# A change to a kernel

A Trainium2 kernel in raw Bass. Each change is traced through the code before it is run; then its result is given, and at the end why.

## The inputs

From the reference program:

~~~python
kernel_name = 'mk_flamingo_gated_d1_seqx_r8_3669c9'
~~~

The reference program's inputs, by name, type and shape:

~~~text
x: float32 [32, 128, 128]
ctx_1024: float32 [32, 120, 128]
mask_SxS2_ik0: int32 [128, 120]
g_xattn: float32 [1]
g_ffn: float32 [1]
L0_xattn_Wq: float32 [128, 128]
L0_xattn_bq: float32 [128]
L0_xattn_Wk: float32 [128, 128]
L0_xattn_bk: float32 [128]
L0_xattn_Wv: float32 [128, 128]
L0_xattn_bv: float32 [128]
L0_xattn_Wo: float32 [128, 128]
L0_xattn_bo: float32 [128]
L0_ffn_gate_w: float32 [128, 8]
L0_ffn_gate_b: float32 [8]
L0_ffn_w1: float32 [8, 128, 512]
L0_ffn_b1: float32 [8, 512]
L0_ffn_w2: float32 [8, 512, 128]
L0_ffn_b2: float32 [8, 128]
~~~

## The kernel

This version passes the check below. Parts that the changes do not touch are left out, as marked.

~~~python
from contextlib import ExitStack
import concourse.bass as bass
from concourse import mybir
F32 = mybir.dt.float32
F32R = mybir.dt.float32r
I32 = mybir.dt.int32
U32 = mybir.dt.uint32
ALU = mybir.AluOpType
ACT = mybir.ActivationFunctionType
AX_X = mybir.AxisListType.X
B, LQ, D = 32, 128, 128
LK = 120
# ... lines 13 to 15 left out
GB = 4
NG = B // GB
HG = 4
NHG = NH // HG
NP = GB * NHG
TOK = GB * LQ
# ... lines 22 to 25 left out
EXTRAS = {0: (("V", 0), ("C", 1)), 1: (("K", 1), ("PROJ", -1)),
# ... lines 27 to 32 left out
TS = 256
TH = TS // 128
FULL = [(2 * n * TOK - NE * (TS - 1)) // TS for n in LAST[:-1]]
HS = 128
SINGLES = NE + 1
PAIRED = ((2 * NG * TOK + NE * (HS - 1)) // HS - SINGLES + 1) // 2
# ... lines 39 to 42 left out
CAP = NG * TOK
NJ = CAP // TS
ROWS = NE * CAP + NE * TS
W_B1 = FF + NC * D
W_B2 = W_B1 + NC
WROW = W_B2 + D
NW = 6
NZ = 6
ROUTE_1, ROUTE = 4, 17
R_COUNT = 10
R_POS = 13
NTAB = 12
ZW, Z_TOK, Z_EXP = D + 4, D, D + 1
NYO = 10
NDP = NYO + 6
TRASH = 2 + NDP * TS
# ... lines 59 to 67 stand in the diff
LEAD = TH + 1
OPENING = ((-2, (0, 1)), (-1, (2,)))
CA = NC // TH
PAIRS = 4
DRAIN_PAIRS = {32: 4, 33: 3, 34: 2, 35: 3, 36: 2, 37: 2}
NEVER = 10 ** 6
def tile_order():
    pairs = NTB[NB - 1]
    run = -(-pairs // ((SINGLES + 1) // 2))
    order, single = [(b, i) for b in range(NB - 1) for i in range(NTB[b])], 0
# ... lines 78 to 88 left out
HALF = [(n, r) for n in range(NT) for r in range(halves(n))]
NH2 = len(HALF)
HALF0 = [HALF.index((n, 0)) for n in range(NT)] + [NH2]
SUBS = 2 * (NH2 + TH)
# ... lines 93 to 111 left out
STEPS = [o[0] for o in OPENING] + list(range(SUBS // 2))
STEP = {i: m for m, i in enumerate(STEPS)}
def rows_in(i):
    if i < 0:
        return dict(OPENING)[i]
    return (i + LEAD,) if i + LEAD < NH2 else ()
# ... lines 118 to 123 left out
ZT_THROUGH = [sum(1 for i in STEPS[:m + 1] if rows_in(i)) for m in range(len(STEPS))]
YO_THROUGH = [sum(1 for i in STEPS[:m + 1] if rows_out(i) is not None) for m in range(len(STEPS))]
H_THROUGH = [sum(len(chunks(i)) for i in range(a + 1)) for a in range(NH2)]
def send_plan():
    plan, sent = {}, 0
    for i in range(NH2 + TH):
        most = (i % 4 == 1) if i in BESIDE else 1 if i <= max(BESIDE) else 1 + (i % 3 == 0)
        made = max(i - TH + 1, 0)
        n = made - sent if i == NH2 + TH - 1 else min(most, made - sent)
# ... lines 133 to 144 left out
    G, p = divmod(k, GB)
    found = []
    for one in EXTRAS[p]:
        F = G + one[1] if one else -1
# ... lines 149 to 155 left out
def riding(F):
    return ("RANK", F) not in ENTRY
# ... lines 158 to 162 left out
ENTRY = entry_order()
def rank_with(k):
    G, p = divmod(k + 1, GB)
    return G - 2 if p == 1 and 0 <= G - 2 < NG and riding(G - 2) else None
def at(group, per_group, k):
    return group * per_group + k
def wait(eng, sem, value):
    if value > 0:
        eng.wait_ge(sem, value)
def build(nc, x, ctx, mask, g_x, g_f, wq, bq, wk, bk, wv, bv, wo, bo, gate_w, gate_b, w1, b1, w2, b2,
          ident, sel, iota, hmask, out):
    with ExitStack() as es:
        def sb(name, shape, dt=F32):
            return es.enter_context(nc.sbuf_tensor(name, shape, dt))
        def ps(name):
            return es.enter_context(nc.psum_tensor(name, [128, 512], F32))
        def sem(name):
# ... lines 180 to 187 stand in the diff
        ctx_sb = sb("ctx_sb", [LK, B, D])
        I = sb("I", [128, 128])
        I_r = sb("I_r", [128, 128], F32R)
        iota_sb = sb("iota_sb", [128, NE])
        it_i = sb("it_i", [128, NIT], I32)
        it = sb("it", [128, NIT])
        tok_i = sb("tok_i", [128, B], I32)
        tokf = sb("tokf", [128, B])
        tri_i = sb("tri_i", [128, 128], I32)
        tri = sb("tri", [128, 128], F32R)
# ... lines 198 to 212 left out
        tf = sb("tf", [128, 1])
# ... lines 214 to 219 left out
        wv_sb = sb("wv_sb", [128, D])
        bv_sb = sb("bv_sb", [128, 1])
        bvb = sb("bvb", [128, 128])
        wo_sb = sb("wo_sb", [128, D])
        bo_sb = sb("bo_sb", [128, D])
# ... lines 225 to 227 left out
        b2t = sb("b2t", [NE, D])
# ... lines 229 to 236 left out
        z1 = sb("z1", [128, GB, D])
        z2 = sb("z2", [128, 2, GB, ZW])
        z1T = sb("z1T", [128, TOK])
        cT = sb("cT", [128, KEYS])
        Q = sb("Q", [128, 2, TOK])
# ... lines 242 to 247 left out
        PT = sb("PT", [LK, NPT, HG * LQ])
        orec = sb("orec", [128, LQ])
        OT = sb("OT", [128, 2, TOK])
        xb = sb("xb", [128, GB, D])
        z2T = sb("z2T", [128, TOK])
        gs = sb("gs", [128, GB, NE])
        tot = sb("tot", [128, NE])
        top = sb("top", [128, GB, 8])
        idx = sb("idx", [128, GB, 8], U32)
        idxf = sb("idxf", [128, GB, 2])
        diff = sb("diff", [128, GB])
# ... lines 259 to 265 stand in the diff
        pe8 = sb("pe8", [128, GB, NE])
        pm = sb("pm", [128, 2, GB, NE])
        posf = sb("posf", [128, NG, 2, GB])
        posu = sb("posu", [128, NG, 2, GB], U32)
        tcmp = sb("tcmp", [128, NE, NJ])
        nt8 = sb("nt8", [128, NE])
        all8 = sb("all8", [128, NE])
        g8 = sb("g8", [128, NE])
        st8 = sb("st8", [128, NE])
        left8 = sb("left8", [128, NE])
# ... lines 276 to 283 left out
        rowa = sb("rowa", [128, NTM])
        rowt = sb("rowt", [128, NTM])
        tab = sb("tab", [128, NPH, 2, NTM], I32)
        wbuf = sb("wbuf", [128, NW, WROW])
        zin = sb("zin", [128, NZ, TH, ZW])
        zT = sb("zT", [128, 2, TS])
        H = sb("H", [128, 2, NC, TS])
        yo = sb("yo", [128, NYO, TH, D])
        dpos = sb("dpos", [128, NDP, TH], U32)
        dsum = sb("dsum", [128, NDP, TH])
# ... lines 294 to 300 stand in the diff
        Eb = ps("E")
        Ob = ps("O")
        Ub = ps("U")
        in_begin = sem("in_begin")
        in_id = sem("in_id")
        in_wk = sem("in_wk")
        in_wq = sem("in_wq")
        in_b = sem("in_b")
        in_hm = sem("in_hm")
# ... lines 310 to 318 left out
        out_done = sem("out_done")
# ... lines 320 to 325 left out
        e_free = sem("e_free")
        s_ready = sem("s_ready")
        s_free = sem("s_free")
# ... lines 329 to 338 left out
        o_free = sem("o_free")
# ... lines 340 to 343 left out
        z2_done = sem("z2_done")
        b2p_ready = sem("b2p_ready")
        route_step = sem("route_step")
# ... lines 347 to 351 left out
        used_step = sem("used_step")
        scat = [sem(f"scat{r}") for r in range(2)]
        w_in = [sem(f"w_in{r}") for r in range(NW)]
        z_in = [sem(f"z_in{r}") for r in range(NZ)]
        zt_done = sem("zt_done")
        u_ready = sem("u_ready")
        h_done = sem("h_done")
        y_ready = sem("y_ready")
        yo_done = sem("yo_done")
# ... lines 361 to 372 stand in the diff
        N_WPK = 16 * (NE + 3)
        X_PARTS = ((GB, 2 * GB), (2 * GB, B))
        C_PARTS = ((0, GB), (GB, 2 * GB), (2 * GB, B))
        def group_x(G):
            return X[:, G * GB:(G + 1) * GB, :]
        def batch_x(G, i):
            return X[:, G * GB + i, :]
        def bank(*key):
            return Sb[ENTRY[key]] if ENTRY[key] < NHG else Eb
        def ranked(eng, F):
            if riding(F):
                eng.wait_ge(rank_read, sum(1 for f in range(F + 1) if riding(f)))
            else:
                freed(eng, "RANK", F)
        def ready(eng, *key):
            eng.wait_ge(e_ready, ENTRY[key] + 1)
        def freed(eng, *key):
            eng.wait_ge(e_free, ENTRY[key] + 1)
        def copied(eng, n):
            if n >= 0 and n % NHG >= 2:
                eng.wait_ge(pt_act, 2 * (n // NHG) + n % NHG - 1)
            elif n >= 0:
                eng.wait_ge(pt_dve, 2 * (n // NHG) + n % NHG + 1)
        def t_bank(n):
            return Ub if in_u(n) else Tb
        def u_bank(a):
            return Tb if late_u(a) else Ub
        def y_bank(m):
            return Sb[m % 2]
# ... lines 402 to 410 left out
        def h_part(q):
            return slice(q % 2 * HS, q % 2 * HS + HS)
        def fetched(c0, c1):
            u = c0 // UB
            if u < 3:
                room = yg[:, u, :]
            elif u < 6:
                room = Kb[:].rearrange("p a j k -> p (a j k)")[:, (u - 3) * UB * 2 * D:(u - 2) * UB * 2 * D]
            else:
                room = (Q, OT)[u - 6][:].rearrange("p a t -> p (a t)")
            return room.rearrange("p (i k d) -> p i k d", k=2, d=D)[:, c0 - u * UB:c1 - u * UB, :, :]
# ... lines 422 to 428 stand in the diff
            sp.dma_start(I[:], ident).then_inc(in_id, 16)
            b0, b1_ = C_PARTS[0]
            sp.dma_start(ctx_sb[:, b0:b1_, :], ctx[b0:b1_].rearrange("b k d -> k b d")).then_inc(in_ctx[0], 16)
            sp.dma_start(mask_i[:], mask).then_inc(in_mask, 16)
            sp.dma_start(wv_sb[:], wv).then_inc(in_wv, 16)
            for dst, src in ((gx, g_x), (gf, g_f), (bo_sb, bo), (bg_sb, gate_b), (iota_sb, iota)):
                sp.dma_start(dst[:], src.partition_broadcast(128)).then_inc(in_const, 16)
            for dst, src in ((wo_sb[:], wo), (bv_sb[:], bv), (wg_sb[:], gate_w), (b2_sb[:], b2)):
                sp.dma_start(dst, src).then_inc(in_const, 16)
            for r, (b0, b1_) in enumerate(X_PARTS):
                sp.dma_start(X[:, b0:b1_, :], x[b0:b1_].rearrange("b q d -> q b d")).then_inc(in_x[r], 16)
                c0, c1 = C_PARTS[r + 1]
                sp.dma_start(ctx_sb[:, c0:c1, :], ctx[c0:c1].rearrange("b k d -> k b d")).then_inc(in_ctx[r + 1], 16)
# ... lines 442 to 455 left out
            def load_w(n):
                ph, i = TILES[n]
                wait(sp, yo_done, HALF0[max(n - NW + 1, 0)])
# ... lines 459 to 462 left out
            def load_z(n):
# ... lines 464 to 468 left out
                if n >= NZ:
                    sp.wait_ge(zt_done, ZT_THROUGH[STEP_OF_ROWS[HALF0[n - NZ + 1] - 1]])
                row = sp.value_load(tab[0:1, ph, 0, i:i + 1], min_val=0, max_val=ROWS - UNIT[ph])
                sp.dma_start(zin[:, n % NZ, 0:halves(n), :], zs[bass.ds(row, UNIT[ph])].rearrange("(h p) d -> p h d", p=128)
                             ).then_inc(z_in[n % NZ], 16)
            def load_results(n):
                c0, c1 = LOADS[n]
                sp.dma_start(fetched(c0, c1).rearrange("p i k d -> p (i k) d"),
                             res[TRASH:].rearrange("(p c) d -> p c d", p=LQ)[:, 2 * c0:2 * c1, :]).then_inc(yg_in[n], 16)
# ... lines 478 to 505 stand in the diff
                while z_next < min(n + NZ, ahead) or w_next < min(n + NW, ahead):
                    if z_next < min(n + NZ, ahead):
                        load_z(z_next)
                        z_next += 1
# ... lines 510 to 528 stand in the diff
            for n in range(len(STORES)):
                result(n)
            sp.wait_ge(out_done, 16 * len(STORES))
        @block.tensor
        def _(pe):
            mm = nc.tensor.matmul
            def entry(*key):
                if ENTRY[key] >= len(FIRST):
                    pe.wait_ge(e_free, ENTRY[key])
                return bank(*key)
            def z_entry(G):
                a = entry("Z", G)
                pe.wait_ge(z1_done, G + 1)
                for i in range(GB):
                    last = nc.tensor.transpose(a[:, i * LQ:(i + 1) * LQ], z1[:, i, :], I[:])
                last.then_inc(e_ready, 1)
            def c_entry(G):
                a = entry("C", G)
                pe.wait_ge(in_ctx[min(G, 2)], 16)
                for i in range(GB):
                    last = nc.tensor.transpose(a[:, i * LK:(i + 1) * LK], ctx_sb[:, G * GB + i, :], I[0:LK, 0:LK])
                last.then_inc(e_ready, 1)
            def k_entry(G):
                a = entry("K", G)
                freed(pe, "C", G)
                mm(a[:, 0:KEYS], wk_sb[:].rearrange("p g r -> p (g r)"), cT[:], start=True, stop=True).then_inc(e_ready, 1)
            def q_entry(G):
                a = entry("Q", G)
                freed(pe, "Z", G)
                mm(a[:], wq_sb[:].rearrange("p g r -> p (g r)"), z1T[:], start=True, stop=True).then_inc(e_ready, 1)
            def v_entry(G):
                a = entry("V", G)
                freed(pe, "C", G)
                for i in range(GB):
                    last = mm(a[0:LK, i * D:(i + 1) * D], cT[:, i * LK:(i + 1) * LK], wv_sb[:], start=True, stop=True)
                last.then_inc(e_ready, 1)
            def add_mask(n):
                if n < NHG:
                    freed(pe, FIRST[n], 0)
                else:
                    pe.wait_ge(s_free, n - NHG + 1)
                mm(Sb[n % NHG][:, 0:HG * LK].rearrange("p (j k) -> p j k", j=HG), I_r[:],
                   mb_r[:].unsqueeze(1).broadcast_to((128, HG, LK)), start=True, stop=False)
            def scores(k):
                G, i = divmod(k, GB)
                if i == 0:
                    freed(pe, "Q", G)
                    pe.wait_ge(kb_done, G + 1)
                    pe.wait_ge(kb_first, 1)
                for g in range(NHG):
                    r = slice(32 * g, 32 * g + 32)
                    mm(Sb[g][:, 0:HG * LK].rearrange("p (j k) -> p j k", j=HG), Q[r, G % 2, i * LQ:(i + 1) * LQ],
                       Kb[r, G % 2, :, i * LK:(i + 1) * LK], start=False, stop=True,
                       tile_position=(32 * g, 0)).then_inc(s_ready, 1)
            def transposes(n):
                pe.wait_ge(s_free, n + 1)
                copied(pe, prior_t(n))
                for j in range(HG):
                    last = nc.tensor.transpose(t_bank(n)[0:LK, j * LQ:(j + 1) * LQ], P[:, n % 4, j, :], I[:])
                last.then_inc(t_ready, 1)
            def values(k):
# ... lines 590 to 592 left out
                if i == 0:
                    freed(pe, "V", G)
                pe.wait_ge(o_free, k + 1)
                for g in range(NHG):
                    for j in range(HG):
                        mm(Ob[32 * j:32 * j + 32, 0:LQ], Vm[:, G % 2, i * HG + j, 32 * g:32 * g + 32],
                           PT[:, (NHG * k + g) % NPT, j * LQ:(j + 1) * LQ],
                           start=(g == 0), stop=(g == NHG - 1), tile_position=(0, 32 * j))
            def sums(k):
                for g in range(NHG):
                    for j in range(HG):
                        last = mm(Ob[32 * j:32 * j + 32, LQ:2 * LQ], oneV[:, g, :],
                                  PT[:, (NHG * k + g) % NPT, j * LQ:(j + 1) * LQ],
                                  start=(g == 0), stop=(g == NHG - 1), tile_position=(0, 32 * j))
                F = rank_with(k)
                if F is not None:
                    last = ranks(F, Ob[:, 2 * LQ:512])
                last.then_inc(pv_done, 1)
            def proj_entry(G):
                a = entry("PROJ", G)
                pe.wait_ge(o_free, at(G, GB, GB) + 1)
                for i in range(GB):
                    last = mm(a[:, i * D:(i + 1) * D], OT[:, G % 2, i * LQ:(i + 1) * LQ], wo_sb[:], start=True, stop=True)
                last.then_inc(e_ready, 1)
            def z2_entry(F):
                a = entry("Z2", F)
                pe.wait_ge(z2_done, F + 1)
                for i in range(GB):
                    last = nc.tensor.transpose(a[:, i * LQ:(i + 1) * LQ], z2[:, F % 2, i, 0:D], I[:])
                last.then_inc(e_ready, 1)
            def gate_entry(F):
                a = entry("GATE", F)
                freed(pe, "Z2", F)
                for i in range(GB):
                    last = mm(a[:, i * NE:(i + 1) * NE], z2T[:, i * LQ:(i + 1) * LQ], wg_sb[:], start=True, stop=True)
                last.then_inc(e_ready, 1)
            def ranks(F, a):
                c0 = F * GB
                pe.wait_ge(route_step, at(F, ROUTE, R_COUNT))
                mm(a[:, 0:GB * NE], tri[:], Mh[:].rearrange("p i e -> p (i e)"), start=True, stop=False)
                last = mm(a[:, 0:GB * NE], ones[:], CU[:, c0:c0 + GB, :].rearrange("p i e -> p (i e)"), start=False,
                          stop=True)
                if F + 1 in LAST:
                    last = mm(a[:, GB * NE:(GB + 1) * NE], ones[:], CU[:, c0 + GB, :], start=True, stop=True)
# ... lines 637 to 640 left out
            entries = {"Z": z_entry, "C": c_entry, "K": k_entry, "Q": q_entry, "V": v_entry, "PROJ": proj_entry,
                       "Z2": z2_entry, "GATE": gate_entry, "RANK": rank_entry}
            def first_product(a):
                n, r = HALF[a]
                pe.wait_ge(w_in[n % NW], 16 * (n // NW + 1))
                pe.wait_ge(zt_done, ZT_THROUGH[STEP_OF_ROWS[HALF0[n + 1] - 1]])
                if a >= 2:
                    pe.wait_ge(h_done, H_THROUGH[a - 2])
                elif late_u(a):
# ... lines 650 to 654 left out
                for c, h in enumerate(chunks(a)):
                    last = mm(u_bank(a)[:, c * w:(c + 1) * w], wbuf[:, n % NW, h * 128:(h + 1) * 128],
                              rows, start=True, stop=True)
                last.then_inc(u_ready, 1)
            def y_step(i):
                m = STEP[i]
                y = y_bank(m)
                if m >= 2:
                    wait(pe, yo_done, YO_THROUGH[m - 2])
                    wait(pe, zt_done, ZT_THROUGH[m - 2])
                else:
                    pe.wait_ge(s_free, NHG * (B - 1) + m + 1)
                q = rows_out(i)
                if q is not None:
                    n = HALF[q][0]
                    pe.wait_ge(h_done, H_THROUGH[HALF0[n + 1] - 1])
                    for c in range(NC):
                        last = mm(y[:, 2 * 128:3 * 128], H[:, q // 2 % 2, c, h_part(q)],
                                  wbuf[:, n % NW, FF + c * D:FF + (c + 1) * D], start=(c == 0), stop=(c == NC - 1))
                for q in rows_in(i):
                    n, h = HALF[q]
                    c0 = 3 if i != OPENING[0][0] else 2 + q % 2
                    pe.wait_ge(z_in[n % NZ], 16 * (n // NZ + 1))
                    last = nc.tensor.transpose(y[:, c0 * 128:(c0 + 1) * 128], zin[:, n % NZ, h, 0:D], I[:])
                last.then_inc(y_ready, 1)
            def pair(keys):
                for j in keys:
# ... lines 682 to 684 left out
                    elif i < NH2:
                        first_product(i)
            def round_(k):
# ... lines 688 to 703 left out
                if k == 0:
                    pe.wait_ge(prep_dve, 16)
                    pe.wait_ge(b2t_done, 1)
                    mm(Ob[:, 0:D], bvb[:], wo_sb[:], start=True, stop=True).then_inc(bvo_ready, 1)
# ... lines 708 to 718 left out
            add_mask(0)
            add_mask(1)
            q_entry(0)
            add_mask(2)
            add_mask(3)
            scores(0)
            pe.wait_ge(in_wv, 16)
            v_entry(0)
            pe.wait_ge(in_const, N_CONST)
            nc.tensor.transpose(Ob[0:NE, D:2 * D], b2_sb[:], I[:]).then_inc(b2p_ready, 1)
# ... lines 729 to 734 stand in the diff
                act.wait_ge(max_done, n + 1)
                wait(act, t_ready, n - 3)
                a = Sb[n % NHG]
                for j in range(HG):
                    ins = nc.scalar.activation(P[:, n % 4, j, :], a[:, j * LK:(j + 1) * LK], ACT.Exp,
                                               bias=nmax[:, n % 4, j:j + 1])
                ins.then_inc(s_free, 1)
            def copy_pt(n):
                act.wait_ge(t_ready, n + 1)
                wait(act, pv_done, n // NHG - 1)
                nc.scalar.copy(PT[:, n % NPT, :], t_bank(n)[0:LK, :]).then_inc(pt_act, 1)
            def evict(name, G):
                key = (name, G)
                a = bank(*key)
                if name == "Z":
                    ready(act, *key)
                    nc.scalar.copy(z1T[:], a[:]).then_inc(e_free, 1)
                elif name == "V":
# ... lines 753 to 755 left out
                    nc.scalar.copy(Vm[:, G % 2, :, :].rearrange("p b (g c) -> p (b g) c", g=NHG)[:, :, 0:DK],
                                   a[0:LK, :].rearrange("p (h d) -> p h d", d=DK)).then_inc(e_free, 1)
                elif name == "C":
                    ready(act, *key)
                    nc.scalar.copy(cT[:], a[:, 0:KEYS]).then_inc(e_free, 1)
                elif name == "K":
                    ready(act, *key)
                    wait(act, kb_done, G)
                    nc.scalar.activation(Kt[:], a[:, 0:KEYS], ACT.Identity, bias=bkn[:, 0:1]).then_inc(e_free, 1)
                elif name == "Z2":
                    ready(act, *key)
                    nc.scalar.copy(z2T[:], a[:]).then_inc(e_free, 1)
                elif name == "Q":
                    ready(act, *key)
                    nc.scalar.activation(Q[:, G % 2, :], a[:], ACT.Identity, bias=bqn[:, 0:1]).then_inc(e_free, 1)
            def hidden(a):
# ... lines 772 to 777 left out
                for c, h in enumerate(chunks(a)):
                    half = H[:, a // 2 % 2, h, :] if halves(n) == TH else H[:, a // 2 % 2, h, h_part(a)]
                    nc.scalar.activation(half, u_bank(a)[:, c * w:(c + 1) * w], ACT.Relu,
                                         bias=wbuf[:, n % NW, W_B1 + h:W_B1 + h + 1]).then_inc(h_done, 1)
            def pair(keys):
                for j in keys:
                    if j % 2 == 0 and j // 2 < NH2:
                        hidden(j // 2)
            def round_(k):
# ... lines 787 to 796 left out
                if k == 0:
# ... lines 798 to 800 left out
                    nc.scalar.activation(tf[:], gf[:], ACT.Tanh).then_inc(tanh_done, 1)
                    act.wait_ge(b2p_ready, 1)
                    nc.scalar.copy(b2t[:], Ob[0:NE, D:2 * D]).then_inc(b2t_done, 1)
# ... lines 804 to 815 left out
                if p == 0 and 0 <= G - 2 < NG:
                    act.wait_ge(route_step, at(G - 2, ROUTE, ROUTE_1))
                    nc.scalar.activation(ediff[:], diff[:], ACT.Exp).then_inc(ediff_done, 1)
            act.dma_start(wk_sb[:], wk[:, :, 0:32]).then_inc(in_wk, 16)
            act.dma_start(wq_sb[:], wq[:, :, 0:32]).then_inc(in_wq, 16)
            act.dma_start(bk_raw[:], bk).then_inc(in_b, 16)
            act.dma_start(bq_raw[:], bq).then_inc(in_b, 16)
            act.dma_start(hm[:], hmask).then_inc(in_hm, 16)
            evict("C", 0)
            evict("Z", 0)
            act.wait_ge(prep_dve, 3)
            evict("K", 0)
            evict("Q", 0)
# ... lines 829 to 835 stand in the diff
                    second = fetched(c, c + 1)[:, 0, 1, :]
                    ins = nc.scalar.activation(second, second, ACT.Copy, scale=weight(c, 1))
                ins.then_inc(weighed, 1)
        @block.gpsimd
        def _(pool):
            def rstd(mv, r, done, G):
                nc.gpsimd.tensor_tensor(r[:, 0, :], mv[:, :, 1], eps4[:], ALU.add).then_inc(done, 1)
                pool.wait_ge(done, at(G, 2, 1))
                nc.gpsimd.tensor_tensor(r[:, 1, :], r[:, 0, :], mhalf4[:], ALU.pow).then_inc(done, 1)
            def normalise(dst, G, mv, r, done, r_done, batches=range(GB)):
                pool.wait_ge(r_done, at(G, 2, 2))
                for i in batches:
                    ins = nc.gpsimd.tensor_scalar(dst[:, i, :], batch_x(G, i), mv[:, i, 0:1], r[:, 1, i:i + 1],
                                                  ALU.subtract, ALU.mult)
                if batches[-1] == GB - 1:
                    ins.then_inc(done, 1)
            def masked_keys(G, heads):
                if heads[0] == 0:
                    freed(pool, "K", G)
                    if G >= 2:
                        pool.wait_ge(s_ready, NP * (G - 1))
                for j in heads:
                    ins = nc.gpsimd.tensor_scalar(Kb[:, G % 2, j, :], Kt[:], hm[:, j:j + 1], None, ALU.mult)
                if heads[-1] == HG - 1:
                    ins.then_inc(kb_done, 1)
            def residual_base(G):
                if G >= 1:
                    freed(pool, "PROJ", G - 1)
                nc.gpsimd.tensor_tensor(xb[:], group_x(G), bo_sb[:].unsqueeze(1).broadcast_to((128, GB, D)),
                                        ALU.add).then_inc(xb_done, 1)
# ... lines 866 to 868 left out
            def scatter(F, part, parts):
                if part == 0:
                    if F == 0:
                        pool.wait_ge(zs_clear, 16)
                    pool.wait_ge(z2_done, F + 1)
                    pool.wait_ge(route_step, at(F, ROUTE, R_POS))
# ... lines 875 to 881 left out
            def scatter_out(i):
# ... lines 883 to 886 left out
                pool.wait_ge(yo_done, q + 1)
# ... lines 888 to 893 left out
            def drain(i):
# ... lines 895 to 898 left out
                if i == ROOT_AT:
                    pool.wait_ge(ln2_step, at(NG - 1, 2, 2))
# ... lines 901 to 909 left out
            def rows(F):
                if 0 <= F < NG:
                    pool.wait_ge(ln2_step, at(F, 2, 2))
# ... lines 913 to 915 left out
                    normalise(z2[:, F % 2, :, 0:D], F, mv2[:], rstd2[:], z2_done, rstd2_done)
            def round_(k):
# ... lines 918 to 928 left out
                elif p == 1 and k < B:
# ... lines 930 to 935 left out
                elif p == 2 and k < B:
                    rows(G - 1)
                    keys(G + 1, 2)
                elif p == 3 and k < B:
# ... lines 940 to 944 left out
                    if G + 2 < NG:
                        pool.wait_ge(ln1_step, at(G + 2, 2, 2))
                        rstd(mv1[:, G + 2], rstd1[:, G + 2], rstd1_done, G + 2)
                else:
                    if k == B:
                        behind_sums(k)
                        for n in range(2, GB):
                            half(G - 3, n)
            nc.gpsimd.memset(eps4[:], EPS)
# ... lines 954 to 960 stand in the diff
            nc.gpsimd.memset(z2[:, :, :, D:ZW], 0.0)
            nc.gpsimd.memset(oneV[:], 0.0).then_inc(const_done, 1)
            pool.wait_ge(const_done, 2)
            for g in range(NHG):
                ins = nc.gpsimd.memset(oneV[:, g, DK * g:DK * g + DK], 1.0)
            ins.then_inc(const_done, 1)
            pool.wait_ge(ln1_step, at(0, 2, 2))
            rstd(mv1[:, 0], rstd1[:, 0], rstd1_done, 0)
            pool.wait_ge(z1_done, 1)
            nc.gpsimd.memset(Vm[:, 1, :, :], 0.0).then_inc(const_done, 1)
            nc.gpsimd.memset(zero[:], 0.0).then_inc(prep_pool, 1)
            freed(pool, "K", 0)
            pool.wait_ge(in_hm, 16)
            nc.gpsimd.tensor_scalar(Kb[:, 0, 0, :], Kt[:], hm[:, 0:1], None, ALU.mult).then_inc(kb_done, 1)
            pool.wait_ge(ln1_step, at(1, 2, 2))
# ... lines 976 to 979 left out
            pool.wait_ge(o_free, 1)
            for k in range(B + 1):
                round_(k)
            for i in range(NH2 + TH):
                drain(i)
        @block.vector
        def _(dve):
# ... lines 987 to 989 left out
            def stats(stat, mv, G, step):
                wait(dve, step, at(G, 2, 0))
# ... lines 992 to 994 left out
                dve.wait_ge(step, at(G, 2, 1))
# ... lines 996 to 999 left out
            def row_max(n):
                dve.wait_ge(s_ready, n + 1)
                if n >= 4:
                    dve.wait_ge(s_free, n - 3)
                v.tensor_reduce(nmax[:, n % 4, :], Sb[n % NHG][:, 0:HG * LK].rearrange("p (j k) -> p j k", j=HG),
# ... lines 1005 to 1009 left out
            def slots(F, a):
                ins = v.tensor_tensor(pe8[:], a[:, 0:GB * NE].rearrange("p (i e) -> p i e", i=GB),
                                      ebase[:].unsqueeze(1).broadcast_to((128, GB, NE)), ALU.add)
                if F + 1 in LAST:
                    ins = v.tensor_scalar(tot[:], a[:, GB * NE:(GB + 1) * NE],
                                          float(-HS if F + 1 == NG else 1 - TS), None, ALU.add)
                return ins
            def unload(k):
                dve.wait_ge(pv_done, k + 1)
                G, i = divmod(k, GB)
                v.reciprocal(orec[:], Ob[:, LQ:2 * LQ]).then_inc(orec_done, 1)
                F = rank_with(k)
                if F is not None:
                    slots(F, Ob[:, 2 * LQ:512]).then_inc(rank_read, 1)
                dve.wait_ge(orec_done, k + 1)
                if i == 0 and G >= 2:
                    ready(dve, "PROJ", G - 2)
                v.tensor_tensor(OT[:, G % 2, i * LQ:(i + 1) * LQ], Ob[:, 0:LQ], orec[:], ALU.mult).then_inc(o_free, 1)
            def residual(G):
                ready(dve, "PROJ", G)
                dve.wait_ge(xb_done, G + 1)
                v.tensor_tensor(group_x(G), bank("PROJ", G)[:].rearrange("p (i d) -> p i d", i=GB), xb[:],
                                ALU.add).then_inc(e_free, 1)
            def route(F, part):
                count = [(0, 0, ROUTE_1, R_COUNT, R_COUNT, R_POS)[part]]
                def then(ins, needed=True):
                    count[0] += 1
                    ins.then_inc(route_step, 1)
                    if needed:
                        dve.wait_ge(route_step, at(F, ROUTE, count[0]))
                if part == 0:
                    ready(dve, "GATE", F)
                    v.tensor_tensor(gs[:], bank("GATE", F)[:, 0:GB * NE].rearrange("p (i e) -> p i e", i=GB),
                                    bg_sb[:].unsqueeze(1).broadcast_to((128, GB, NE)),
                                    ALU.add).then_inc(e_free, 1)
                elif part == 1:
                    freed(dve, "GATE", F)
# ... lines 1047 to 1049 left out
                    then(ins)
# ... lines 1051 to 1053 left out
                    then(ins)
                    then(v.tensor_tensor(diff[:], top[:, :, 1], top[:, :, 0], ALU.subtract), False)
                    then(v.tensor_copy(idxf[:], idx[:, :, 0:2]))
                    assert count[0] == ROUTE_1
                elif part == 2:
                    dve.wait_ge(route_step, at(F, ROUTE, ROUTE_1))
                    c0 = F * GB
                    for k in range(2):
                        ins = v.tensor_tensor(hot[:, F, k, :, :], iota_sb[:].unsqueeze(1).broadcast_to((128, GB, NE)),
                                              idxf[:, :, k].unsqueeze(2).broadcast_to((128, GB, NE)), ALU.is_equal)
                    then(ins)
                    then(v.tensor_tensor(Mh[:], hot[:, F, 0, :, :], hot[:, F, 1, :, :], ALU.add))
                    for i in range(GB):
                        then(v.tensor_tensor(CU[:, c0 + i + 1, :], CU[:, c0 + i, :].bitcast(F32),
                                             Mh[:, i, :].bitcast(F32), ALU.add))
                    assert count[0] == R_COUNT
                elif part == 3:
                    ready(dve, "RANK", F)
                    slots(F, bank("RANK", F)).then_inc(e_free, 1)
                elif part == 4:
                    ranked(dve, F)
                    then(v.tensor_tensor(pm[:], hot[:, F, :, :, :], pe8[:].unsqueeze(1).broadcast_to((128, 2, GB, NE)), ALU.mult))
                    then(v.tensor_reduce(posf[:, F, :, :], pm[:], AX_X, ALU.add))
                    dve.wait_ge(z2_done, F + 1)
                    v.tensor_copy(z2[:, F % 2, :, Z_TOK], tokf[:, F * GB:(F + 1) * GB])
                    v.tensor_copy(z2[:, F % 2, :, Z_EXP], idxf[:, :, 0])
                    then(v.tensor_copy(posu[:, F, :, :], posf[:, F, :, :]), False)
                    assert count[0] == R_POS
                else:
# ... lines 1083 to 1090 stand in the diff
                count = [(0, 1, 5, 9, NTAB)[part]]
                def then(ins, needed=True):
                    count[0] += 1
                    ins.then_inc(table_step, 1)
                    if needed:
                        dve.wait_ge(table_step, NTAB * b + count[0])
                if part == 0:
                    if b < NB:
                        ranked(dve, LAST[b] - 1)
                        v.tensor_tensor(tcmp[:], jt[:].unsqueeze(1).broadcast_to((128, NE, NJ)),
# ... lines 1101 to 1103 left out
                        then(v.tensor_reduce(all8[:], tcmp[:], AX_X, ALU.add))
                    else:
                        v.scalar_tensor_tensor(odd8[:], all8[:], float(TS), tot[:], ALU.mult, ALU.subtract).then_inc(tot_read, 1)
# ... lines 1107 to 1109 left out
                        then(v.scalar_tensor_tensor(all8[:], all8[:], 2.0, odd8[:], ALU.mult, ALU.add))
                elif part == 1:
                    then(v.tensor_tensor(nt8[:], all8[:], used[:, 0:NE], ALU.subtract), False)
                    then(v.tensor_tensor(g8[:], all8[:], used[:, 1:NE + 1], ALU.subtract))
                    then(v.tensor_tensor(tend[:], upto[:], nt8[:].unsqueeze(1).broadcast_to((128, NE, NE)), ALU.mult))
                    then(v.tensor_reduce(end8[:], tend[:], AX_X, ALU.add))
                    assert count[0] == 5
                elif part == 2:
                    then(v.tensor_tensor(icmp[:, 0:nt, :], end8[:].unsqueeze(1).broadcast_to((128, nt, NE)),
                                         it[:, 0:nt].unsqueeze(2).broadcast_to((128, nt, NE)), ALU.is_le))
                    then(v.tensor_tensor(imul[:, 0:nt, :], icmp[:, 0:nt, :], g8[:].unsqueeze(1).broadcast_to((128, nt, NE)),
                                         ALU.mult), False)
                    then(v.tensor_reduce(exf[:, b, 0:nt], icmp[:, 0:nt, :], AX_X, ALU.add))
                    then(v.tensor_reduce(stf[:, 0:nt], imul[:, 0:nt, :], AX_X, ALU.add))
                    assert count[0] == 9
                elif part == 3:
                    then(v.scalar_tensor_tensor(rowa[:, 0:nt], exf[:, b, 0:nt], float(CAP // UNIT[b]), it[:, 0:nt], ALU.mult, ALU.add))
                    v.tensor_scalar(tab[:, b, 1, 0:nt], exf[:, b, 0:nt], float(NE - 1), None, ALU.min)
                    then(v.scalar_tensor_tensor(rowt[:, 0:nt], rowa[:, 0:nt], first[:, b:b + 1], stf[:, 0:nt], ALU.add,
                                                ALU.subtract))
                    then(v.tensor_scalar(tab[:, b, 0, 0:nt], rowt[:, 0:nt], float(UNIT[b]), float(ROWS - UNIT[b]), ALU.mult,
                                         ALU.min), False)
                    assert count[0] == NTAB
                else:
# ... lines 1134 to 1137 left out
                    kept(v.tensor_scalar(left8[:], st8[:], -1.0, float(nt), ALU.mult, ALU.add), 2)
                    kept(v.scalar_tensor_tensor(left8[:], left8[:], 0.0, nt8[:], ALU.max, ALU.min), 3)
                    kept(v.tensor_tensor(used[:, 0:NE], used[:, 0:NE], left8[:], ALU.add), 4)
                    if b < NB - 1:
                        kept(v.tensor_scalar(first[:, b + 1:b + 2], used[:, 0:1], 1.0, None, ALU.add), 5)
                    else:
                        kept(v.tensor_scalar(used[:, 0:NE], used[:, 0:NE], float(TH), None, ALU.mult), 5)
                        kept(v.tensor_scalar(first[:, NB:NB + 1], used[:, 0:1], float(TH), None, ALU.add), 6)
            def y_step(i):
# ... lines 1147 to 1150 left out
                if rows:
                    n, h = HALF[rows[-1]]
                    hs = halves(n)
                    if rows[0] == HALF0[n]:
                        b, c = TILES[n]
                        v.scalar_tensor_tensor(dsum[:, n % NDP, 0:hs], zin[:, n % NZ, 0:hs, Z_EXP], exf[:, b, c:c + 1],
                                               zin[:, n % NZ, 0:hs, Z_TOK], ALU.not_equal, ALU.add).then_inc(dsum_done, 1)
# ... lines 1158 to 1166 left out
                    ins.then_inc(zt_done, 1)
                q = rows_out(i)
                if q is not None:
                    n, h = HALF[q]
                    wait(dve, y_out[n % NYO], sent(n % NYO, n))
                    v.tensor_tensor(yo[:, n % NYO, h, :], y[:, 2 * 128:3 * 128], wbuf[:, n % NW, W_B2:WROW],
                                    ALU.add).then_inc(yo_done, 1)
            def step(keys):
                for j in keys:
                    if j % 2:
                        y_step(j // 2)
                        if j // 2 in BEHIND:
# ... lines 1179 to 1191 stand in the diff
                ins.then_inc(prep_dve, 1)
                if needed:
                    dve.wait_ge(prep_dve, done[0])
            def round_(k):
                ks = PLAN.get(k, [])
                G, p = divmod(k, GB)
                first, second = entries_of(k)
                if k < B:
                    for g in range(NHG):
                        row_max(NHG * k + g)
                if k == 0:
                    dve.wait_ge(in_const, N_CONST)
                    dve.wait_ge(tanh_done, 2)
                    made(v.tensor_scalar(wo_sb[:], wo_sb[:], tx[:, 0:1], None, ALU.mult), False)
                    made(v.tensor_scalar(bo_sb[:], bo_sb[:], tx[:, 0:1], None, ALU.mult), False)
                    made(v.tensor_scalar(bvb[:], one_f[:], bv_sb[:, 0:1], None, ALU.mult), False)
# ... lines 1208 to 1214 left out
                if k == 0:
                    dve.wait_ge(bvo_ready, 1)
                    v.scalar_tensor_tensor(bo_sb[:], Ob[:, 0:D], mtmp[:, 3:4], bo_sb[:], ALU.mult, ALU.add).then_inc(o_free, 1)
# ... lines 1218 to 1220 left out
                if k == B + 2:
                    dve.wait_ge(rstd2_done, 2 * NG)
                    dve.wait_ge(scat[(NG - 1) % 2], 16 * 2 * GB * ((NG - 1) // 2))
                    for i in range(GB):
                        ins = v.tensor_scalar(z2[:, (NG - 1) % 2, i, 0:D], batch_x(NG - 1, i), mv2[:, i, 0:1],
                                              rstd2[:, 1, i:i + 1], ALU.subtract, ALU.mult)
                    ins.then_inc(z2_done, 1)
# ... lines 1228 to 1238 left out
                if p == 1 and 0 <= G - 1 < NG:
                    freed(dve, "PROJ", G - 1)
# ... lines 1241 to 1262 left out
            taken = {"PROJ": residual,
# ... lines 1264 to 1268 left out
            made(v.tensor_copy(I_r[:], I[:]), False)
            dve.wait_ge(in_wq, 16)
            made(v.tensor_scalar(wq_sb[:], wq_sb[:], isq, None, ALU.mult), False)
            dve.wait_ge(in_b, 32)
            for g in range(NHG):
                r = slice(32 * g, 32 * g + 32)
                v.tensor_scalar(bqn[r, :], bq_raw[r, g:g + 1], isq, None, ALU.mult)
# ... lines 1276 to 1278 left out
            for i in range(GB):
                ins = v.tensor_scalar(z1[:, i, :], batch_x(0, i), mv1[:, 0, i, 0:1], rstd1[:, 0, 1, i:i + 1], ALU.subtract, ALU.mult)
            ins.then_inc(z1_done, 1)
            dve.wait_ge(in_mask, 16)
            made(v.tensor_scalar(mbias[:], mask_i[:], 0.0, MASKED, ALU.is_equal, ALU.mult))
            made(v.tensor_copy(mb_r[:], mbias[:]), False)
            freed(dve, "K", 0)
            dve.wait_ge(in_hm, 16)
            for j in range(1, HG):
                ins = v.tensor_scalar(Kb[:, 0, j, :], Kt[:], hm[:, j:j + 1], None, ALU.mult)
# ... lines 1289 to 1292 left out
            made(v.tensor_tensor(mtmp[:, 3:4], mtmp[:, 1:2], mtmp[:, 2:3], ALU.mult), False)
            dve.wait_ge(prep_pool, 3)
            v.memset(one_f[:], 1.0)
            v.tensor_copy(tokf[:], tok_i[:])
            v.tensor_copy(own[:].rearrange("p n h -> p (n h)"), own_i[:])
            made(v.tensor_copy(it[:], it_i[:]))
            made(v.tensor_copy(ones[:], one_f[:]), False)
            made(v.tensor_scalar(tri[:], tri_i[:], 0.0, None, ALU.is_gt), False)
            v.memset(first[:], 1.0)
            v.memset(used[:], 0.0)
            v.tensor_scalar(ebase[:], it[:, 0:NE], float(CAP), float(TS), ALU.mult, ALU.add)
            v.tensor_scalar(jt[:], it[:, 0:NJ], float(TS), None, ALU.mult)
            made(v.tensor_tensor(upto[:], it[:, 0:NE].unsqueeze(1).broadcast_to((128, NE, NE)),
                                 it[:, 0:NE].unsqueeze(2).broadcast_to((128, NE, NE)), ALU.is_le))
# ... lines 1307 to 1314 stand in the diff
           L0_xattn_Wv, L0_xattn_bv, L0_xattn_Wo, L0_xattn_bo, L0_ffn_gate_w, L0_ffn_gate_b, L0_ffn_w1,
           L0_ffn_b1, L0_ffn_w2, L0_ffn_b2):
    import numpy as np
    import concourse.bacc as bacc
    from concourse.bass_utils import run_bass_kernel_spmd
    r = np.arange(128)
    rows = np.stack([(4 * (r // 8 % 4) + g) * DK + r % DK for g in range(NHG)])
    def stacked(w):
        return np.ascontiguousarray(np.transpose(np.asarray(w)[rows], (2, 0, 1)))
    def stacked_bias(b):
# ... lines 1325 to 1331 left out
    arrays = {
# ... lines 1333 to 1335 left out
        "wv": c(a(L0_xattn_Wv).T), "bv": c(a(L0_xattn_bv).reshape(D, 1)),
# ... lines 1337 to 1340 left out
        "ident": np.eye(128, dtype=np.float32), "sel": sel, "iota": np.arange(NE, dtype=np.float32),
# ... lines 1342 to 1345 left out
    for name, v in arrays.items():
        named[f"in_{name}"] = v
        args.append(nc.dram_tensor(f"in_{name}", v.shape, mybir.dt.from_np(v.dtype), kind="ExternalInput").ap())
    out = nc.dram_tensor("out_0", (B, LQ, D), F32, kind="ExternalOutput").ap()
# ... lines 1350 to 1352 left out
~~~

## The check

Each version is built for the chip and then run in the instruction-level simulator with its race detector on. The run must end, and the outputs must be finite and agree with the reference within bounds. A version can fail by a data race, a semaphore race, a deadlock, NaN or inf, wrong values, a read of memory that it has not written, or a refusal by the build. The simulator fills memory that was never written with NaN and refuses most reads of bytes that still belong to an earlier tile.

## Change 1, to the kernel above

~~~diff
--- before.py
+++ after.py
@@ -59,9 +59,9 @@
 UB = GB
 NU = B // UB
 SU = 2
+NSB = 8
 LOADS = [(0, SU), (SU, UB)] + [(UB * u, UB * u + UB) for u in range(1, NU)]
 STORES = [(UB * u, UB * u + UB) for u in range(NU - 1)] + [(B - UB, B - SU), (B - SU, B)]
-BACK = 4
 NPT = 8
 ZROW = 8 * ZW
 NIT = 48
@@ -180,8 +180,6 @@
             return es.enter_context(nc.semaphore(name))
         zs = nc.dram_tensor("zs", [ROWS, ZW], F32, kind="Internal").ap()
         res = nc.dram_tensor("res", [TRASH + 2 * B * LQ, D], F32, kind="Internal").ap()
-        xd = nc.dram_tensor("xd", [B * LQ, D], F32, kind="Internal").ap()
-        pwd = nc.dram_tensor("pwd", [B * LQ, 2], F32, kind="Internal").ap()
         wpk = nc.dram_tensor("wpk", [NE, 128, WROW], F32, kind="Internal").ap()
         b2d = nc.dram_tensor("b2d", [NE, D], F32, kind="Internal").ap()
         X = sb("X", [128, B, D])
@@ -259,7 +257,7 @@
         ediff = sb("ediff", [128, GB])
         esum = sb("esum", [128, GB])
         prec = sb("prec", [128, GB])
-        pw = sb("pw", [128, NG, GB, 2])
+        pw = sb("pw", [128, NG, 2, GB])
         hot = sb("hot", [128, NG, 2, GB, NE])
         Mh = sb("Mh", [128, GB, NE], F32R)
         CU = sb("CU", [128, B + 1, NE], F32R)
@@ -294,7 +292,6 @@
         own_i = sb("own_i", [128, NDP * TH], I32)
         own = sb("own", [128, NDP, TH])
         yg = sb("yg", [128, 3, UB * 2 * D])
-        pwt = sb("pwt", [128, B, 2])
         spare = sb("spare", [128, 1])
         Sb = [ps(f"S{g}") for g in range(NHG)]
         Tb = ps("T")
@@ -361,12 +358,8 @@
         dsum_done = sem("dsum_done")
         y_out = [sem(f"y_out{r}") for r in range(NYO)]
         yg_in = [sem(f"yg_in{r}") for r in range(len(LOADS))]
-        comb_first = sem("comb_first")
+        summed = sem("summed")
         weighed = sem("weighed")
-        xd_done = sem("xd_done")
-        x_back = sem("x_back")
-        pwd_done = sem("pwd_done")
-        pwt_in = sem("pwt_in")
         comb_done = sem("comb_done")
         block = es.enter_context(nc.Block())
         N_CONST = 16 * 9
@@ -422,7 +415,9 @@
         def loaded(eng, c):
             eng.wait_ge(yg_in[next(n for n, (c0, c1) in enumerate(LOADS) if c0 <= c < c1)], 16)
         def weight(c, k):
-            return pwt[:, c, k:k + 1]
+            return pw[:, c // GB, k, c % GB:c % GB + 1]
+        def sum_bank(c):
+            return (Sb[2], Sb[3], Eb, Ob, Ub, Tb, Sb[0], Sb[1])[c // SU % NSB]
         @block.sync
         def _(sp):
             sp.dma_start(X[:, 0:GB, :], x[0:GB].rearrange("b q d -> q b d")).then_inc(in_begin, 16)
@@ -478,28 +473,8 @@
             def result(n):
                 c0, c1 = STORES[n]
                 sp.wait_ge(comb_done, c1 // SU)
-                sp.dma_start(out.rearrange("b q d -> (b q) d").rearrange("(p c) d -> p c d", p=128)[:, c0:c1, :],
-                             X[:, c0:c1, :]).then_inc(out_done, 16)
-            def keep_x(G):
-                freed(sp, "PROJ", G)
-                sp.dma_start(xd[G * TOK:(G + 1) * TOK].rearrange("(b q) d -> q b d", q=LQ), group_x(G)).then_inc(xd_done, 16)
-            def keep_pw(G):
-                sp.wait_ge(route_step, at(G, ROUTE, ROUTE))
-                sp.dma_start(pwd[G * TOK:(G + 1) * TOK].rearrange("(b q) k -> q b k", q=LQ), pw[:, G, :, :]).then_inc(pwd_done, 16)
-            def load_x(n):
-                if n == 0:
-                    sp.wait_ge(z2_done, NG)
-                    sp.wait_ge(xd_done, 16 * NG)
-                c = slice(n * B // BACK, (n + 1) * B // BACK)
-                sp.dma_start(X[:, c, :], xd.rearrange("(p c) d -> p c d", p=128)[:, c, :]).then_inc(x_back, 16)
-            def load_pw():
-                sp.wait_ge(pwd_done, 16 * NG)
-                sp.dma_start(pwt[:], pwd.rearrange("(p c) k -> p c k", p=128)).then_inc(pwt_in, 16)
+                sp.dma_start(out[c0:c1].rearrange("b q d -> q b d"), X[:, c0:c1, :]).then_inc(out_done, 16)
             sp.wait_ge(wpk_done, N_WPK)
-            for G in range(NG - 2):
-                keep_x(G)
-                if G < NG - 3:
-                    keep_pw(G)
             w_next = z_next = 0
             for n in range(NT):
                 ahead = FULL[-1] if ROUND_OF.get(2 * HALF0[n + 1] - 1, NEVER) <= GB * (NG + 1) + 1 else NT
@@ -510,19 +485,6 @@
                     if w_next < min(n + NW, ahead):
                         load_w(w_next)
                         w_next += 1
-                if n == 0:
-                    keep_x(NG - 2)
-                    keep_pw(NG - 3)
-                elif n == 1:
-                    keep_x(NG - 1)
-                elif n == 5:
-                    keep_pw(NG - 2)
-                if 5 <= n < 5 + BACK:
-                    load_x(n - 5)
-                elif n == 5 + BACK:
-                    keep_pw(NG - 1)
-                elif n == 12:
-                    load_pw()
             stored(sp)
             for n in range(len(LOADS)):
                 load_results(n)
@@ -729,6 +691,28 @@
             for k in range(NR):
                 round_(k)
             pair(range(PLANNED, SUBS))
+            freed(pe, "PROJ", NG - 1)
+            pe.wait_ge(s_free, NHG * B)
+            pe.wait_ge(e_free, len(ENTRY))
+            pe.wait_ge(o_free, B + 1)
+            def base(n):
+                c = n * SU
+                mm(sum_bank(c)[:, 0:SU * D], I[:], X[:, c:c + SU, :].rearrange("p i d -> p (i d)"), start=True, stop=False)
+            for n in range(NSB):
+                if n == 4:
+                    pe.wait_ge(h_done, H_THROUGH[NH2 - 1])
+                if n == 6:
+                    pe.wait_ge(yo_done, NH2)
+                    pe.wait_ge(zt_done, ZT_THROUGH[-1])
+                base(n)
+            for n in range(B // SU):
+                c = n * SU
+                pe.wait_ge(weighed, n + 1)
+                mm(sum_bank(c)[:, 0:SU * D].rearrange("p (i d) -> p i d", d=D), I[:], fetched(c, c + SU)[:, :, 1, :],
+                   start=False, stop=True).then_inc(summed, 1)
+                if 1 <= n and n - 1 + NSB < B // SU:
+                    pe.wait_ge(comb_done, n)
+                    base(n - 1 + NSB)
         @block.scalar
         def _(act):
             def exps(n):
@@ -829,7 +813,6 @@
             for k in range(NR):
                 round_(k)
             pair(range(PLANNED, SUBS))
-            act.wait_ge(pwt_in, 16)
             for c0 in range(0, B, SU):
                 loaded(act, c0)
                 for c in range(c0, c0 + SU):
@@ -954,7 +937,7 @@
             nc.gpsimd.memset(mhalf4[:], -0.5)
             nc.gpsimd.iota(it_i[:], pattern=[[1, NIT]], base=0, channel_multiplier=0).then_inc(prep_pool, 1)
             nc.gpsimd.iota(tri_i[:], pattern=[[1, 128]], base=0, channel_multiplier=-1).then_inc(prep_pool, 1)
-            nc.gpsimd.iota(tok_i[:], pattern=[[2 * LQ, B]], base=TRASH, channel_multiplier=2)
+            nc.gpsimd.iota(tok_i[:], pattern=[[2, B]], base=TRASH, channel_multiplier=2 * B)
             nc.gpsimd.iota(own_i[:], pattern=[[128, NDP * TH]], base=2, channel_multiplier=1).then_inc(prep_pool, 1)
             nc.gpsimd.memset(Vm[:, 0, :, :], 0.0).then_inc(const_done, 1)
             nc.gpsimd.memset(CU[:, 0, :].bitcast(F32), 0.0)
@@ -1083,8 +1066,8 @@
                     dve.wait_ge(ediff_done, F + 1)
                     then(v.tensor_scalar(esum[:], ediff[:], 1.0, None, ALU.add))
                     then(v.reciprocal(prec[:], esum[:]))
-                    then(v.tensor_scalar(pw[:, F, :, 0], prec[:], tf[:, 0:1], None, ALU.mult))
-                    then(v.tensor_tensor(pw[:, F, :, 1], pw[:, F, :, 0], ediff[:], ALU.mult), False)
+                    then(v.tensor_scalar(pw[:, F, 0, :], prec[:], tf[:, 0:1], None, ALU.mult))
+                    then(v.tensor_tensor(pw[:, F, 1, :], pw[:, F, 0, :], ediff[:], ALU.mult), False)
                     assert count[0] == ROUTE
             def table(b, part):
                 nt = NTB[b]
@@ -1179,13 +1162,11 @@
                             table(*BEHIND[j // 2])
             def combine(c0):
                 loaded(dve, c0)
+                dve.wait_ge(summed, c0 // SU + 1)
                 for c in range(c0, c0 + SU):
-                    v.scalar_tensor_tensor(X[:, c, :], fetched(c, c + 1)[:, 0, 0, :], weight(c, 0), X[:, c, :],
-                                           ALU.mult, ALU.add).then_inc(comb_first, 1)
-                dve.wait_ge(comb_first, c0 + SU)
-                dve.wait_ge(weighed, c0 // SU + 1)
-                v.tensor_tensor(X[:, c0:c0 + SU, :], X[:, c0:c0 + SU, :], fetched(c0, c0 + SU)[:, :, 1, :],
-                                ALU.add).then_inc(comb_done, 1)
+                    ins = v.scalar_tensor_tensor(X[:, c, :], fetched(c, c + 1)[:, 0, 0, :], weight(c, 0),
+                                                 sum_bank(c)[:, c % SU * D:(c % SU + 1) * D], ALU.mult, ALU.add)
+                ins.then_inc(comb_done, 1)
             done = [0]
             def made(ins, needed=True):
                 done[0] += 1
@@ -1307,8 +1288,6 @@
             for k in range(NR):
                 round_(k)
             step(range(PLANNED, SUBS))
-            dve.wait_ge(pwt_in, 16)
-            dve.wait_ge(x_back, 16 * BACK)
             for c0 in range(0, B, SU):
                 combine(c0)
 def kernel(x, ctx_1024, mask_SxS2_ik0, g_xattn, g_ffn, L0_xattn_Wq, L0_xattn_bq, L0_xattn_Wk, L0_xattn_bk,
~~~

### Trace

1. The hunks in order.
- Constants: `NSB = 8` is added and `BACK` removed.
- DRAM: `xd` and `pwd` are removed.
- SBUF: `pw` becomes [128, NG, 2, GB] and `pwt` is removed.
- Semaphores: `summed` is added. `comb_first`, `xd_done`, `x_back`, `pwd_done` and `pwt_in` are removed.
- Helpers: `weight` indexes `pw`. `sum_bank` maps a pair of batches to one of eight PSUM banks.
- SP: `result` stores in batch/query layout. `keep_x`, `keep_pw`, `load_x`, `load_pw` and their calls are removed.
- PE: a tail of `base` and accumulate matmuls is added.
- ACT: the `pwt_in` wait is removed.
- Pool: `tok_i` has a new pattern.
- DVE: the `pw` writes are reindexed, `combine` is rewritten, and two tail waits are removed.

2. Token layout. The new iota gives row TRASH + 2b + 64q, since `channel_multiplier=2 * B`. `load_results` views `res[TRASH:]` as "(p c) d" with p=128, so each partition owns 64 rows.
- Row 64q + 2b + k falls on partition q, column 2b+k.
- `fetched` splits that into i=b, k. For b=31, q=127, k=1 the offset is 8191, the last row of 2·32·128.
- X is held as [q, b, d], so the reload through `xd` is no longer needed. `out[c0:c1].rearrange("b q d -> q b d")` matches it.
- The values are far below 2^24, so the copy to `tokf` is exact. The layout closes.

3. Weights. `pw[:, F, 0, :]` takes `prec*tf` and `pw[:, F, 1, :]` takes that times `ediff`, both [128, GB]. For c=13, `weight(13, 1)` is `pw[:, 3, 1, 1:2]`, a [128, 1] operand for group 3, batch 1. Index and shape agree.

4. Does anything order the `pw` writes before ACT reads them, now that `pwt_in` is gone? The last write has `then(..., False)`.
- ACT waits `loaded`, that is `yg_in`. SP issues that DMA after `stored(sp)`, whose body is left out. Its name and the `y_out` semaphores indicate a wait for all result scatters.
- Scatters follow `pool.wait_ge(yo_done, q + 1)`, and DVE increments `yo_done`.
- Is route part 5 of the last group before the final `yo_done` in DVE order? In the passing code SP waited at n=10 for `route_step` of NG-1. By then only tiles up to about 15 are loaded, of at least 32 (8192 rows at 256). Later tiles could not be loaded until part 5 had run, so the last `y_step` follows it in DVE program order, which the diff does not alter.
- The Trainium skill states that VectorE's queue is strict FIFO and that an engine-attached increment fires on completion. `combine` on DVE also reads `pw` only after the same `loaded` wait. Closed through that chain.

5. PE tail, bank by bank. `sum_bank(2n)` for n=0..7 is Sb[2], Sb[3], Eb, Ob, Ub, Tb, Sb[0], Sb[1]: all eight banks, each once. Each group covers columns 0:256, so 1 KiB of a 2 KiB bank.
- Sb[2], Sb[3]: score readers are `row_max` and `exps`. `exps` waits `max_done` and ends with `s_free`. PE waits `s_free >= 4*32 = 128`, the total. Early entries placed in Sb are covered by `e_free`.
- Eb: `pe.wait_ge(e_free, len(ENTRY))` covers every evacuated entry. Each entry gives one increment, so the count is reachable.
- Ob: `o_free >= B + 1 = 33`. One comes from the `bo_sb` fold and 32 from `unload`. Riding `slots` reads Ob earlier on DVE than the `o_free` instruction. The `b2t` read is followed by `b2t_done`, which PE waits at k=0.
- Ub, Tb (n=4, 5): `h_done >= H_THROUGH[NH2 - 1]` is the last ReLU chunk. The older P transposes in these banks were copied to PT before the value products.
- Sb[0], Sb[1] (n=6, 7): `yo_done >= NH2` and `zt_done >= ZT_THROUGH[-1]` cover both kinds of reader of `y_bank`.
No bank is rewritten under a reader.

6. Can these waits hang? All come after `pair(range(PLANNED, SUBS))`, so PE has already issued the matmuls that DVE and ACT consume. No consumer of those depends on the new tail. They close.

7. The accumulate loop, by hand, with B//SU = 16.
- n=0: wait `weighed >= 1`, accumulate, `summed`=1. No base.
- n=1: wait `weighed >= 2`, accumulate, `summed`=2, then wait `comb_done >= 1`, then base(8) into Sb[2]. DVE's combine 0 needs only `summed >= 1`, already issued.
- n=8: wait `comb_done >= 8`, then base(15) into Sb[1].
- n=9..15: the base condition n+7 < 16 fails. Pair 15 accumulates into base(15).
base(n+7) reuses the bank of pair n-1, and `comb_done >= n` says pair n-1 has been read. No cycle forms: ACT's `weighed` needs neither PE nor DVE's combine.

8. PSUM bits. `base` has `start=True`, which clears the bank's bits, not its data, and overwrites the columns it names. The second matmul, `start=False`, names the same 256 columns, where the bits are set, so it adds. The Trainium skill warns that two groups open in one bank and quadrant clobber each other. Here each bank has one group open at a time, since a base returns only eight pairs later.

9. Operands. Both matmuls take `I` in F32 with 256 moving columns. `X[:, c:c+2, :]` is contiguous. `fetched(c, c+2)[:, :, 1, :]` is [128, 2, 128] with step 256, matching the 3-D output view. Pairs never straddle a unit because UB=4. The room Q or OT holds 2·512 = 1024 floats, which is exactly 4·2·128.
An identity product adds zero times every other partition, so NaN would spread. But each token's second row is scattered and loaded, and X is finite.
`combine` reads `fetched` rows, `pw` and one PSUM tensor and writes SBUF, within the one-PSUM-input rule.

10. X ordering. `base` reads X after `freed(pe, "PROJ", NG - 1)`, incremented by DVE's `residual`, its last writer before the tail. DVE overwrites pair m only after `summed >= m+1`. base(m) is earlier on PE, and matmuls complete in program order. base(n+7) touches other columns than combine n. Pool's LN2 reads of X precede `z2_done`, which DVE waits for in route part 4, before `combine`.
The second rows are scaled by ACT, then `weighed`, then read by PE. PE inherits the DMA arrival through ACT's wait. DVE reads only the k=0 halves, which ACT does not write.

11. Stores. `comb_done` rises once per pair, on the second of two in-order DVE instructions. `result` waits `c1 // SU`: the first store waits 2, the last 16. Consistent.

12. Removed SP waits. `freed(sp, "PROJ", G)` and the `route_step` waits also delayed tile loads. `load_w` keeps `yo_done`, `load_z` keeps `zt_done`; their scatter and table waits are in left-out lines. The removed blocks waited for residuals, routing, `z2_done` and their own copies, not for scatter completion, so data arrival had to be waited elsewhere. For `load_results`, Q and Kb reads reach DVE through `s_ready`, and OT reads through the PROJ entry. DVE's final `yo_done` carries both to SP.

13. Weighing. No fault is found. The riskiest new access is ACT's read of `pw` with no direct wait; `loaded(act, c0)` closes it through scatter and `yo_done`. What remains is the hidden bodies of `stored` and the load helpers. The forecast is a pass.

Verdict before the run: it passes the check (chance of passing: 88 in 100).

### Result

The version passed the check. It also gave the right result on a Trainium2 chip.

## Why change 1 passed

A near version failed with a data race:

~~~text
PsumBankConflict: PSUM bank conflict (core 0): DVE READ(S2) and the earlier PE WRITE(S2) both use PSUM bank 2, partitions 0-31, and nothing orders them: the earlier instruction is PE instruction #2546 and engine DVE is only synchronized with PE instructions through #2545.
Prior Instruction I-5035 :  PE Matmult wait:S[weighed]>=2 out=[dt.float32@S2_set+256:[[512, 128], [1, 256]]] in=[dt.float32@yg_set+640:[[3072, 128], [256, 2], [1, 128]], dt.float32@I_set:[[128, 128], [1, 128]]] start_tensor_calc=False stop_tensor_calc=True tile_size=(128, 128) tile_position=(0, 0)  update:S[summed]++1
[cut]
~~~

From that version to this one (the hunks that bear on the fault; 2 others are left out):

~~~diff
--- before.py
+++ after.py
@@ -417,5 +418,5 @@
             return pw[:, c // GB, k, c % GB:c % GB + 1]
         def sum_bank(c):
-            return (Sb[2], Sb[3], Eb, Ob, Ub, Tb, Sb[0], Sb[1])[c // UB]
+            return (Sb[2], Sb[3], Eb, Ob, Ub, Tb, Sb[0], Sb[1])[c // SU % NSB]
         @block.sync
         def _(sp):
@@ -695,16 +696,22 @@
             pe.wait_ge(e_free, len(ENTRY))
             pe.wait_ge(o_free, B + 1)
-            for u in range(NU):
-                if u == 4:
+            def base(n):
+                c = n * SU
+                mm(sum_bank(c)[:, 0:SU * D], I[:], X[:, c:c + SU, :].rearrange("p i d -> p (i d)"), start=True, stop=False)
+            for n in range(NSB):
+                if n == 4:
                     pe.wait_ge(h_done, H_THROUGH[NH2 - 1])
-                if u == 6:
+                if n == 6:
                     pe.wait_ge(yo_done, NH2)
                     pe.wait_ge(zt_done, ZT_THROUGH[-1])
-                mm(sum_bank(u * UB)[:], I[:], X[:, u * UB:(u + 1) * UB, :].rearrange("p i d -> p (i d)"), start=True, stop=False)
-            for c in range(0, B, SU):
-                pe.wait_ge(weighed, c // SU + 1)
-                i = c % UB
-                mm(sum_bank(c)[:, i * D:(i + SU) * D].rearrange("p (i d) -> p i d", d=D), I[:], fetched(c, c + SU)[:, :, 1, :],
+                base(n)
+            for n in range(B // SU):
+                c = n * SU
+                pe.wait_ge(weighed, n + 1)
+                mm(sum_bank(c)[:, 0:SU * D].rearrange("p (i d) -> p i d", d=D), I[:], fetched(c, c + SU)[:, :, 1, :],
                    start=False, stop=True).then_inc(summed, 1)
+                if 1 <= n and n - 1 + NSB < B // SU:
+                    pe.wait_ge(comb_done, n)
+                    base(n - 1 + NSB)
         @block.scalar
         def _(act):
~~~

The easiest place to break was the bank shared by PE's accumulation and DVE's `combine`. Now `sum_bank` indexes by `c // SU % NSB`, so pairs 0 and 1 use Sb[2] and Sb[3]. While `combine` for pair n reads its bank after `wait_ge(summed, c0 // SU + 1)`, PE may already write pair n+1, but in another bank. Before a bank returns, `pe.wait_ge(comb_done, n)` holds `base(n - 1 + NSB)` until pair n-1 has been read.

The near version used `c // UB`: four batches, so two pairs, shared S2. Its message names PE #2546, which waits `weighed>=2` and writes S2 columns 256 to 511: pair 1. DVE was synchronized with PE only through #2545, likely pair 0's matmul, and the DVE read is likely `combine(0)` on columns 0 to 255; the message cuts it. Pair 0's `summed` does not order pair 1's matmul.

The deciding rule is on the PSUM skill page and agrees with the message: two engines in one bank and 32-partition quadrant collide even at disjoint columns. The page reports wrong data and status 1004 for such overlaps on trn2; no chip run of the near version is shown.

The trace in hindsight. Steps 5, 7 and 8 decided it: each of the eight banks holds one pair, and `comb_done >= n` guards its reuse. The trace did not spell out the neighbouring-pair overlap that the near version hit; it ranked the `pw` read as riskier.

Step 4 is false in "SP waited at n=10": with `BACK = 4`, `5 + BACK` is 9. Its "tiles up to about 15" should be at most indices 0 to 14, as `n + NZ` is 15. The conclusion survives, because later tiles still needed that wait to pass.

Steps 4 and 12 rested on `stored`, and steps 5 and 12 on other left-out bodies. The pass shows no race there in the simulated run; the chip run gave the right result.

To carry over. When a PE accumulation is pipelined against a DVE read of PSUM, check that the pair PE writes next lies in a different bank from the one being read, not merely in other columns, and that bank reuse waits for the reader.
